# Tanh-gated cross-attention followed by a shared MLP and top-two mixture of experts

A Trainium2 kernel in raw Bass, and a series of changes to it. Each change is traced through the code, then its result is given.

Tokens stay in `xres`, 128 partitions by eight groups of 512 columns, and the first loop takes each group through normalisation, masked scores, the gated residual, a second normalisation, gate logits and the choice of two experts. The GpSimd queue scatters normalised rows into per-expert regions of `x_dram`. A second loop over `USED` row blocks loads them back, transposes them, multiplies by expert weights held in `w1_ring` and `w2`, and scatters gated results to `y_dram`. The vector engine adds the first-choice rows, the second-choice rows and the shared MLP into `xres`, and the sync queue stores each group. The engines run as separate instruction streams, ordered only by counted semaphores, and the eight PSUM banks are reused across phases under those counts.

## The inputs

The reference program's inputs, by name, type and shape:

~~~text
x: float32 [64, 64, 128]
ctx_1024: float32 [64, 64, 128]
g_xattn: float32 [1]
g_ffn: float32 [1]
L0_ffn_shared_w1: float32 [512, 128]
L0_ffn_shared_w2: float32 [128, 512]
L0_ffn_experts_w1: float32 [8, 512, 128]
L0_ffn_experts_w2: float32 [8, 128, 512]
L0_ffn_gate_w: float32 [8, 128]
~~~

## The kernel

This version passes the check below. Parts that the changes do not touch are left out, as marked.

~~~python
import concourse.bass as bass
from concourse import mybir
from contextlib import ExitStack
def flamingo_gated_moe(nc, xP, ctxT, g_both, sw1T, sw2T, w1T, w2T, gateT, outP):
    f32 = mybir.dt.float32
    bf16 = mybir.dt.bfloat16
    i32 = mybir.dt.int32
    u32 = mybir.dt.uint32
    ALU = mybir.AluOpType
    ACT = mybir.ActivationFunctionType
    AX = mybir.AxisListType.X
    ds = bass.ds
    P = 128
    S = 64
    D = 128
    T = xP.shape[1]
    H = sw1T.shape[1]
    E = gateT.shape[1]
    K = 2
    TILES = T // P
    HC = H // P
    G = 4
    GROUPS = TILES // G
    GW = G * D
    EPS = 1e-5
    PARTS = 2
    GB = 4
    GC = 6
    STAGES = 3
    STAGE_TILES = (K * GB * G, (GROUPS - GB) * G, (GROUPS - GB) * G)
    FIRST_TILES = STAGE_TILES[0] + STAGE_TILES[1]
    KINDS = 4
    SEGMENTS = KINDS * E
    USED = (K * T + E * (P - 1)) // P
    def whole_pairs(tiles):
        return -(-(tiles * P - E * (2 * P - 1)) // (2 * P))
    PAIRS = whole_pairs(FIRST_TILES)
    FULL = 2 * PAIRS
    EARLY = 2 * whole_pairs(STAGE_TILES[0])
    FIRST_DONE = FIRST_TILES + E - 1
    GC_DONE = FIRST_DONE + (GC - GB) * G
    SPARE = USED - K * TILES
    P_SHIFT = P.bit_length() - 1
    PADS = E + SPARE
    REGION = T + P
    RANKED = 8
    ID, TOP, AT = D, D + 1, D + 1 + RANKED
    ROW = AT + RANKED
    X_RING = 12
    W_RING = 8
    Y_RING = 12
    H_SLOTS = 6
    SET = 4
    X_SETS = 3
    T_AHEAD = 6
    COMBINE_AT = FIRST_DONE + 3
    UNITS = 2 * HC
    UNTIL = (7, 14, 20, 27, 33, 40, 46, 52)
    LEAD = ((52, 54), (54, 56), (57, 58), (59, 60))
    LAST = GROUPS - 1
    sets = [range(max(0, a), min(USED, a + SET)) for a in range(FULL % SET - SET, USED, SET)]
    SETS = len(sets)
    set_of = {b: s for s, blocks in enumerate(sets) for b in blocks}
    set_from = {blocks[0]: s for s, blocks in enumerate(sets)}
    WEIGHTS = PAIRS + USED - FULL
    def weights_of(b):
        return b // 2 if b < FULL else b - PAIRS
    def first_of(i):
        return 2 * i if i < PAIRS else i + PAIRS
    def last_with(b):
        return b | 1 if b < FULL else b
    UP_BANKS, Y_BANKS = ((1, 2), (1, 2, 5, 6)), ((3, 7), (3, 7, 4))
    def bank_of(b, banks):
        return banks[0][b % len(banks[0])] if b < EARLY else banks[1][(b - EARLY) % len(banks[1])]
    def earlier(b, banks):
        return max((a for a in range(b) if bank_of(a, banks) == bank_of(b, banks)), default=-1)
    def up_ahead(b):
        return 2 if b < EARLY else 3
    def units_before(b):
        return range(61 + 2 * b, 62 + 2 * b) if b < 2 else range(0)
    LOADS = ((0, 1), (1, 2), (2, 4), (4, 6), (6, 8))
    load_of = [next(i for i, (a, b) in enumerate(LOADS) if a <= g < b) for g in range(GROUPS)]
    stack = ExitStack()
    with stack:
        def sb(name, shape, dt=f32):
            return stack.enter_context(nc.sbuf_tensor(name, shape, dt))
        def sem(name):
            return stack.enter_context(nc.semaphore(name))
        x_dram = nc.dram_tensor("expert_rows", ((E + 1) * REGION, ROW), f32, kind="Internal").ap()
        y_dram = nc.dram_tensor("y_rows", (K * T + PADS * P, D), f32, kind="Internal").ap()
        y_by_token = [y_dram[k * T:(k + 1) * T, :].rearrange("(p c) d -> p (c d)", p=P) for k in range(K)]
        xres = sb("xres", [P, T])
        kT = sb("kT", [D, T])
        nT = sb("nT", [D, T])
        n = sb("n", [P, TILES, ROW])
        pad = sb("pad", [P, PADS, ROW])
        sw1 = sb("sw1", [D, H])
        sw2 = sb("sw2", [P, HC * D])
        w2 = sb("w2", [P, E * HC * D])
        w1_ring = sb("w1_ring", [D, W_RING, H])
        gT = sb("gT", [D, E])
        ident = sb("ident", [P, P])
        mask = sb("mask", [P, P])
        ident4 = sb("ident4", [P, G, P], bf16)
        before = sb("before", [P, P], bf16)
        not_before = sb("not_before", [P, P], bf16)
        ones = sb("ones", [P, P], bf16)
        expert_row = sb("expert_row", [P, E], u32)
        region_row = sb("region_row", [P, SEGMENTS - E])
        region_share = sb("region_share", [P, PARTS, E, G], bf16)
# ... lines 111 to 165 left out
        tanh_gap = sb("tanh_gap", [P, USED])
        gate = sb("gate", [P, USED])
        dest = sb("dest", [P, USED], i32)
        x_ring = sb("x_ring", [P, X_RING, ROW])
        xT = sb("xT", [D, X_SETS, SET * P])
        hT = sb("hT", [P, H_SLOTS, H])
        y = sb("y", [P, Y_RING, D])
        bank = [stack.enter_context(nc.psum_tensor(f"bank{i}", [P, 512], f32)) for i in range(8)]
        ps_s, ps_q, ps_n = bank[0], bank[1], bank[2]
        ps_logit, ps_pos = bank[3][:, 0:G * E], bank[3][:, G * E:(1 + PARTS) * G * E]
        ps_gc = bank[3][:, (1 + PARTS) * G * E:(1 + PARTS) * G * E + E]
        ps_early = bank[3][:, (1 + PARTS) * G * E + E:(1 + PARTS) * G * E + 2 * E]
        ps_so, ps_sup = [bank[4], bank[7]] * (GROUPS // 2), [bank[5], bank[6]]
        ps_last_sup, ps_last_so = [bank[1], bank[2], bank[5], bank[6]], bank[0]
        ps_x = bank[0]
        shared = kT
        second_rows = [nT[:, g * GW:(g + 1) * GW] for g in range(LAST)] + [q[:, 0]]
        consts_ready = sem("consts_ready")
        pool_steps = sem("pool_steps")
        g_in = sem("g_in")
        gT_in = sem("gT_in")
        x_in = [sem(f"x_in{i}") for i in range(len(LOADS))]
        ctx_in = [sem(f"ctx_in{i}") for i in range(len(LOADS))]
# ... lines 189 to 199 left out
        x1_done = sem("x1_done")
        stats2_part = sem("stats2_part")
        stats2_done = sem("stats2_done")
        rstd2_done = sem("rstd2_done")
        shift2_done = sem("shift2_done")
        pairs_done = sem("pairs_done")
        n_done = sem("n_done")
        nT_psum = sem("nT_psum")
        nT_done = sem("nT_done")
        logit_psum = sem("logit_psum")
        route = sem("route")
        top_done = sem("top_done")
        top_at_done = sem("top_at_done")
        so_far_done = sem("so_far_done")
        pos_psum = sem("pos_psum")
        pos_read = sem("pos_read")
        slots_done = sem("slots_done")
        x_scattered = [sem(f"x_scattered{h}") for h in range(STAGES)]
        count_psum = sem("count_psum")
# ... lines 219 to 230 left out
        scattered = [sem(f"scattered{j}") for j in range(Y_RING)]
        w1_in = [sem(f"w1_in{j}") for j in range(W_RING)]
        xT_psum = sem("xT_psum")
        xT_done = sem("xT_done")
        up_psum = sem("up_psum")
        hT_done = sem("hT_done")
        y_psum = sem("y_psum")
        y_done = sem("y_done")
        y_loaded = [[sem(f"y_loaded{k}_{g}") for g in range(GROUPS)] for k in range(K)]
        half_done = sem("half_done")
        out_done = sem("out_done")
        stored = sem("stored")
        def at_least(eng, semaphore, value):
            if value > 0:
                eng.wait_ge(semaphore, value)
        def last_of(s):
            return sets[s][-1] + 1
        def stage_of(g, k):
            return 0 if g < GB else 1 + k
        def ps_up(b):
            return bank[bank_of(b, UP_BANKS)]
        def ps_y(b):
            return bank[bank_of(b, Y_BANKS)][:, 0:D]
        def group(g):
            return slice(g * GW, (g + 1) * GW)
        def tile(g, t):
            return slice(g * GW + t * D, g * GW + (t + 1) * D)
        def in_range(g):
            return 0 <= g < GROUPS
        def first(g):
            return g, 1
        def second(g):
            return g + 2, 0
        def units_of(step):
            return range(UNTIL[step - 1] if step else 0, UNTIL[step])
        block = stack.enter_context(nc.Block())
        @block.sync
        def _(sp):
            for i, (a, b) in enumerate(LOADS):
                if i == 2:
                    sp.wait_ge(x_in[1], 16)
                sp.dma_start(xres[:, a * GW:b * GW], xP[:, a * GW:b * GW]).then_inc(x_in[i], 16)
                if i >= 2:
                    sp.dma_start(kT[:, a * GW:b * GW], ctxT[:, a * GW:b * GW]).then_inc(ctx_in[i], 16)
                if i == 2:
                    sp.dma_start(sw1[:, :], sw1T).then_inc(sw_in, 16)
                    sp.dma_start(sw2[:, :], sw2T).then_inc(sw_in, 16)
            for half in range(2):
                cols = slice(half * E * H // 2, (half + 1) * E * H // 2)
                sp.dma_start(w2[:, cols], w2T[:, cols]).then_inc(w2_in, 16)
            sp.wait_ge(consts_ready, 3)
            sp.dma_start(x_dram[E * REGION:E * REGION + SPARE * P, :].rearrange("(i p) d -> p i d", p=P), pad[:, E:, :]).then_inc(padded_out, 16)
            end_reg = [sp.alloc_register(f"sp_end{i}") for i in range(2)]
            weight_reg = [sp.alloc_register(f"sp_weight{i}") for i in range(2)]
            row_reg = [sp.alloc_register(f"sp_row{i}") for i in range(2)]
            def fill_end(e):
                sp.reg_load(end_reg[e % 2], end_row[0:1, e:e + 1])
                at = sp.snap(end_reg[e % 2], min_val=e * REGION, max_val=e * REGION + T)
                sp.dma_start(x_dram[ds(at, P), :], pad[:, e, :]).then_inc(padded_out, 16)
            def load_w1(i):
                slot_w = i % W_RING
                b = first_of(i)
                if b in (0, EARLY, FULL):
                    sp.wait_ge(tables_done, (0, EARLY, FULL).index(b) + 1)
                sp.reg_load(weight_reg[i % 2], weight_at[0:1, b:b + 1])
                at = sp.snap(weight_reg[i % 2], min_val=0, max_val=(E - 1) * H)
                at_least(sp, up_psum, last_with(first_of(i - W_RING)) + 1 if i >= W_RING else 0)
                sp.dma_start(w1_ring[:, slot_w], w1T[:, ds(at, H)]).then_inc(w1_in[slot_w], 16)
            def load_x(s):
                at_least(sp, xT_psum, s - X_SETS + 1)
                at_least(sp, gap_done, s - X_SETS + 1)
                for i, b in enumerate(sets[s]):
                    j = s % X_SETS * SET + i
                    sp.reg_load(row_reg[i % 2], row_at[0:1, b:b + 1])
                    at = sp.snap(row_reg[i % 2], min_val=0, max_val=E * REGION + (SPARE - 1) * P)
                    sp.dma_start(x_ring[:, j], x_dram[ds(at, P), :]).then_inc(x_loaded[j], 16)
            def y_complete(until):
                for j in range(Y_RING):
                    sp.wait_ge(scattered[j], 16 * len(range(j, until, Y_RING)))
            def load_y(k, g):
                sp.dma_start(second_rows[g] if k else kT[:, group(g)], y_by_token[k][:, group(g)]).then_inc(y_loaded[k][g], 16)
            def store(g):
                sp.wait_ge(out_done, g + 1)
                sp.dma_start(outP[:, group(g)], xres[:, group(g)]).then_inc(stored, 16)
# ... lines 315 to 322 left out
            for b in range(USED):
# ... lines 324 to 336 left out
                if b == COMBINE_AT:
                    sp.wait_ge(shared_done, LAST)
                    y_complete(FIRST_DONE)
                if b >= COMBINE_AT:
                    for k, g in early_y[2 * (b - COMBINE_AT):2 * (b - COMBINE_AT + 1)]:
                        load_y(k, g)
                if 0 <= b - COMBINE_AT - 6 < GB:
                    store(b - COMBINE_AT - 6)
                if b == GC_DONE + 3:
                    y_complete(GC_DONE)
                    for g in range(GB, GC):
                        load_y(1, g)
            for g in range(GB, GC):
                store(g)
            y_complete(USED)
            for g in range(GC, GROUPS):
                load_y(1, g)
            for g in range(GC, GROUPS):
                store(g)
            sp.wait_ge(stored, 16 * GROUPS)
        @block.gpsimd
        def _(pool):
            step = [0]
            def chained(instruction):
                step[0] += 1
                instruction.then_inc(pool_steps, 1)
                pool.wait_ge(pool_steps, step[0])
            chained(pool.memset(minus_half[:, :], -0.5))
            chained(pool.memset(ident[:, :], 0.0))
# ... lines 366 to 376 left out
            def norm(slot_kind, done):
                slot, kind = slot_kind
                chained(pool.tensor_tensor(rstd[:, slot, kind], var_eps[:, slot, kind], minus_half[:, :], ALU.pow))
                pool.tensor_tensor(shift[:, slot, kind], neg_mean[:, slot, kind], rstd[:, slot, kind], ALU.mult).then_inc(done, 1)
            def norm1(g):
                pool.wait_ge(stats1_done, g + 1)
                norm(first(g), shift1_done)
            def norm2(g):
                pool.wait_ge(stats2_done, g + 1)
                norm(second(g), shift2_done)
# ... lines 387 to 417 left out
            def scatter_x(g, t, k):
                i = g * G + t
                pool.indirect_dma_start(out=x_dram[:, :],
                                        out_offset=bass.IndirectOffsetOnAxis(ap=slot[:, i, k:k + 1], axis=0),
                                        in_=n[:, i, :], in_offset=None).then_inc(x_scattered[stage_of(g, k)], 16)
            def pause():
                chained(pool.memset(spacer[:, :], 0.0))
# ... lines 425 to 439 left out
            def scatter_y(b):
                j = b % Y_RING
                pool.wait_ge(y_done, b + 1)
                pool.indirect_dma_start(out=y_dram[:, :],
                                        out_offset=bass.IndirectOffsetOnAxis(ap=dest[:, b:b + 1], axis=0),
                                        in_=y[:, j], in_offset=None).then_inc(scattered[j], 16)
# ... lines 446 to 455 left out
        def _(act):
            act.dma_start(kT[:, 0:GW], ctxT[:, 0:GW]).then_inc(ctx_in[0], 16)
            act.dma_start(kT[:, GW:2 * GW], ctxT[:, GW:2 * GW]).then_inc(ctx_in[1], 16)
            act.dma_start(tanh_g[:, :], g_both).then_inc(g_in, 16)
            act.dma_start(gT[:, :], gateT).then_inc(gT_in, 16)
            act.preload_act_table(ACT.Silu)
            def centre_and_scale(g):
                slot, kind = first(g)
                if g < GROUPS // 2:
                    act.wait_ge(shift1_done, g + 1)
                else:
                    act.wait_ge(pairs_done, g // 2 - 1)
                at_least(act, attn_psum, g - 1)
                for t in range(G):
                    act.activation(q[:, g % 2, t * D:(t + 1) * D], xres[:, tile(g, t)], ACT.Identity,
                                   bias=shift[:, slot, kind, t:t + 1], scale=rstd[:, slot, kind, t:t + 1]).then_inc(q_done, 1)
            def normalise(g):
                slot, kind = second(g)
                if g < 2:
                    act.wait_ge(shift2_done, g + 1)
                else:
                    act.wait_ge(pairs_done, g // 2)
                for t in range(G):
                    act.activation(n[:, g * G + t, 0:D], xres[:, tile(g, t)], ACT.Identity,
                                   bias=shift[:, slot, kind, t:t + 1], scale=rstd[:, slot, kind, t:t + 1]).then_inc(n_done, 1)
            def evacuate_nT(g):
                act.wait_ge(nT_psum, g + 1)
                act.activation(nT[:, group(g)], ps_n[:, :], ACT.Copy).then_inc(nT_done, 1)
            def after_units(some):
                for u in some:
                    g, j = divmod(u, UNITS)
                    if j % 2 == 0 and in_range(g):
                        i = HC * g + j // 2
                        act.wait_ge(sup_psum, i + 1)
                        at_least(act, sdown_done, g - 1)
                        act.activation(sT[:, g % 2, j // 2], ps_sup[i % 2][:, :], ACT.Silu).then_inc(sT_done, 1)
                    if j == UNITS - 1 and in_range(g - 1):
                        act.wait_ge(sdown_done, g)
                        act.activation(shared[:, group(g - 1)], ps_so[g - 1][:, :], ACT.Copy, scale=tanh_g[:, 1:2])\
                            .then_inc(shared_out, 1)
            centre_and_scale(0)
            act.wait_ge(g_in, 16)
            act.activation(tanh_g[:, :], tanh_g[:, :], ACT.Tanh).then_inc(tanh_done, 1)
            act.wait_ge(tanh_done, 1)
            act.activation(half_g[:, :], tanh_g[:, 1:2], ACT.Copy, scale=0.5).then_inc(tanh_done, 1)
            act.wait_ge(tanh_done, 2)
            centre_and_scale(1)
            normalise(0)
            centre_and_scale(2)
            for s in range(GROUPS):
                evacuate_nT(s)
                some = units_of(s)
                if s % 2 == 0:
                    if s == 0:
                        normalise(1)
                    if in_range(s + 3):
                        centre_and_scale(s + 3)
                    after_units(some[:4])
                    if s > 0 and in_range(s + 1):
                        normalise(s + 1)
                else:
# ... lines 517 to 522 left out
            def set_gates(s):
                act.wait_ge(gap_done, s + 1)
                cols = slice(sets[s][0], last_of(s))
                act.activation(tanh_gap[:, cols], gap[:, cols], ACT.Tanh, scale=0.5).then_inc(gate_done, 1)
                act.wait_ge(gate_done, 2 * s + 1)
                act.activation(gate[:, cols], tanh_gap[:, cols], ACT.Identity, bias=half_g[:, :], scale=half_g[:, :])\
                    .then_inc(gate_done, 1)
            def silu(b):
                act.wait_ge(up_psum, b + 1)
                at_least(act, y_psum, last_with(b - H_SLOTS) + 1 if b >= H_SLOTS else 0)
                act.activation(hT[:, b % H_SLOTS], ps_up(b)[:, :], ACT.Silu).then_inc(hT_done, 1)
            def evacuate_y(b):
                act.wait_ge(y_psum, b + 1)
                at_least(act, scattered[b % Y_RING], 16 * (b // Y_RING))
                act.wait_ge(gate_done, 2 * (set_of[b] + 1))
                act.activation(y[:, b % Y_RING], ps_y(b), ACT.Copy, scale=gate[:, b:b + 1]).then_inc(y_done, 1)
            after_units(range(*LEAD[0]))
            after_units(range(*LEAD[1]))
# ... lines 541 to 544 left out
            for b in range(USED):
                if b in set_from:
                    set_gates(set_from[b])
                after_units(units_before(b))
                for a in range(b + up_ahead(b - 1), min(b + up_ahead(b) + 1, USED)):
                    silu(a)
                evacuate_y(b)
            act.wait_ge(sdown_done, LAST - 1)
            for c in range(HC):
                act.wait_ge(sup_psum, HC * LAST + c + 1)
                act.activation(sT[:, LAST % 2, c], ps_last_sup[c][:, :], ACT.Silu).then_inc(sT_done, 1)
        @block.vector
        def _(dve):
            step = [0]
            def chained(instruction):
                step[0] += 1
                instruction.then_inc(route, 1)
                dve.wait_ge(route, step[0])
            def mean_variance(g, slot_kind, which, part_done):
                slot, kind = slot_kind
                for t in range(G):
                    dve.bn_stats(stats[:, which, g % 2, t, :], xres[:, tile(g, t)]).then_inc(part_done, 1)
                dve.wait_ge(part_done, G * (2 * g + 1))
                for t in range(G):
                    dve.bn_aggr(mv[:, slot, kind, t, :], stats[:, which, g % 2, t, :]).then_inc(part_done, 1)
                dve.wait_ge(part_done, G * (2 * g + 2))
            def for_power(slot_kind):
                slot, kind = slot_kind
                dve.tensor_scalar(neg_mean[:, slot, kind], mv[:, slot, kind, :, 0], -1.0, None, ALU.mult)
                return dve.tensor_scalar(var_eps[:, slot, kind], mv[:, slot, kind, :, 1], EPS, None, ALU.add)
            def statistics1(g):
                dve.wait_ge(x_in[load_of[g]], 16)
                mean_variance(g, first(g), 0, stats1_part)
# ... lines 578 to 589 left out
            def mask_scores(g):
                if g == 0:
                    dve.wait_ge(consts_ready, 1)
                at_least(dve, attn_psum, g - 1)
                dve.wait_ge(s_psum, g + 1)
                dve.tensor_tensor(scores[:, g % 2].rearrange("p (t d) -> p t d", d=P),
                                  ps_s[:, :].rearrange("p (t d) -> p t d", d=P),
                                  mask[:, :].unsqueeze(1).to_broadcast([P, G, P]), ALU.mult).then_inc(scores_done, 1)
            def residual(g):
                if g == 0:
                    dve.wait_ge(tanh_done, 1)
                dve.wait_ge(attn_psum, g + 1)
                dve.scalar_tensor_tensor(out=xres[:, group(g)], in0=ps_q[:, :], scalar=tanh_g[:, 0:1],
                                         in1=xres[:, group(g)], op0=ALU.mult, op1=ALU.add).then_inc(x1_done, 1)
                dve.wait_ge(x1_done, g + 1)
                mean_variance(g, second(g), 1, stats2_part)
            def add_shared(g):
                dve.wait_ge(shared_out, g + 1)
                dve.tensor_tensor(xres[:, group(g)], xres[:, group(g)], shared[:, group(g)], ALU.add).then_inc(shared_done, 1)
            def choose(g):
                tiles = slice(g * G, (g + 1) * G)
                if g == 0:
                    dve.wait_ge(consts_ready, 2)
                dve.wait_ge(logit_psum, g + 1)
                for i in range(g * G, (g + 1) * G):
                    dve.max(out=n[:, i, TOP:TOP + RANKED], in_=ps_logit[:, i % G * E:(i % G + 1) * E]).then_inc(top_done, 1)
                dve.wait_ge(top_done, G * (g + 1))
                for i in range(g * G, (g + 1) * G):
                    dve.max_index(out=n[:, i, AT:AT + RANKED].bitcast(u32), in_max=n[:, i, TOP:TOP + RANKED],
                                  in_values=ps_logit[:, i % G * E:(i % G + 1) * E]).then_inc(top_at_done, 1)
                dve.wait_ge(top_at_done, G * (g + 1))
                chained(dve.tensor_tensor(pick[:, g],
                                          n[:, tiles, AT:AT + K].bitcast(u32).unsqueeze(3).to_broadcast([P, G, K, E]),
                                          expert_row[:, :].unsqueeze(1).unsqueeze(1).to_broadcast([P, G, K, E]),
                                          ALU.is_equal))
                apart = E if g < GB else PARTS * E
                if g < GB:
                    chained(dve.tensor_tensor(to_add[:, 0:E, 1:].rearrange("p e t -> p t e"), pick[:, g, :, 0], pick[:, g, :, 1],
                                              ALU.add))
# ... lines 629 to 635 left out
            def place(g):
# ... lines 637 to 647 left out
                else:
                    dve.tensor_tensor(placed[:, :, :, :].rearrange("p t k e -> p t (k e)"),
                                      pick[:, g].rearrange("p t k e -> p t (k e)"), at, ALU.mult).then_inc(pos_read, 1)
                dve.wait_ge(pos_read, g + 1)
                if g < GB:
                    dve.tensor_reduce(slot[:, tiles, :], placed[:, :, :, :], AX, ALU.max).then_inc(slots_done, 1)
                else:
                    dve.tensor_reduce(slot[:, tiles, 0], placed[:, :, 0, :], AX, ALU.max).then_inc(slots_done, 1)
                    chained(dve.tensor_reduce(second_at[:, (g - GB) * G:(g - GB + 1) * G], placed[:, :, 1, :], AX, ALU.max))
            def count_rows():
                dve.wait_ge(count_psum, 1)
                dve.tensor_copy(count[:, :], ps_pos[:, 0:PARTS * E]).then_inc(count_read, 1)
                dve.wait_ge(count_read, 1)
            def place_second():
                chained(dve.tensor_tensor(offset_at[:, :, :], pick[:, GB:, :, 1, :].rearrange("p g t e -> p (g t) e"),
                                          count[:, 0:E].unsqueeze(1).to_broadcast([P, (GROUPS - GB) * G, E]), ALU.mult))
                chained(dve.tensor_reduce(offset[:, :], offset_at[:, :, :], AX, ALU.add))
                dve.tensor_tensor(slot[:, GB * G:, 1], second_at[:, :], offset[:, :], ALU.add).then_inc(slots_done, 1)
            def whole_blocks(segments, shift):
                chained(dve.tensor_scalar(rows_i[:, segments], rows_i[:, segments], shift, shift, ALU.logical_shift_right,
                                          ALU.logical_shift_left))
                chained(dve.tensor_copy(rows[:, segments], rows_i[:, segments]))
# ... lines 670 to 688 left out
            def tables_early():
                dve.wait_ge(consts_ready, 3)
                chained(dve.tensor_copy(rows_i[:, 0:E], count_early[:, :]))
                whole_blocks(slice(0, E), P_SHIFT + 1)
                chained(dve.tensor_scalar(gain[:, 0:E], rows[:, 0:E], -1.0, float(REGION), ALU.mult, ALU.add))
                chained(dve.tensor_tensor_scan(upto[:, 0:E], ones_s[:, 0:E], rows[:, 0:E], 0.0, ALU.mult, ALU.add))
                look_up(0, EARLY, E, None)
            def early_rows():
                chained(dve.tensor_scalar(capped[:, 1:], upto[:, 0:E], float(EARLY * P), None, ALU.min))
                chained(dve.tensor_tensor(taken[:, :], capped[:, 1:], capped[:, 0:E], ALU.subtract))
                chained(dve.tensor_scalar(base[:, :], taken[:, 0:1], -float(EARLY * P), None, ALU.add))
                chained(dve.tensor_tensor(starts[:, 0:E], region_row[:, 0:E], taken[:, :], ALU.add))
# ... lines 701 to 708 left out
            def region_ends():
                first, total = slice(0, E), slice(2 * E, 3 * E)
                chained(dve.tensor_copy(until[:, first], count[:, 0:E]))
                chained(dve.tensor_tensor(until[:, E:2 * E], count[:, 0:E], count_gc[:, :], ALU.add))
                chained(dve.tensor_tensor(until[:, total], count[:, 0:E], count[:, E:], ALU.add))
                dve.tensor_tensor(end_row[:, :], until[0:1, total], region_row[0:1, 0:E], ALU.add).then_inc(end_row_done, 1)
# ... lines 715 to 742 left out
            for s in range(GROUPS):
# ... lines 744 to 753 left out
                else:
                    if in_range(s + 2):
                        residual(s + 2)
                    if in_range(s + 1):
                        norms(slice(s + 3, s + 5), slice(0, 2) if in_range(s + 3) else slice(0, 1)).then_inc(pairs_done, 1)
                    choose(s)
                    if in_range(s + 3):
# ... lines 761 to 764 left out
            def evacuate_xT(s):
# ... lines 766 to 772 left out
                chained(dve.tensor_tensor(margin[:, cols], x_ring[:, ring, TOP], x_ring[:, ring, TOP + 1], ALU.subtract))
                chained(dve.scalar_tensor_tensor(out=dest[:, cols], in0=is_second[:, cols], scalar=float(T),
                                                 in1=x_ring[:, ring, ID], op0=ALU.mult, op1=ALU.add))
                chained(dve.tensor_scalar(side[:, cols], is_second[:, cols], -2.0, 1.0, ALU.mult, ALU.add))
                dve.tensor_tensor(gap[:, cols], side[:, cols], margin[:, cols], ALU.mult).then_inc(gap_done, 1)
            def add_first(g):
                dve.wait_ge(y_loaded[0][g], 16)
                dve.tensor_tensor(xres[:, group(g)], xres[:, group(g)], kT[:, group(g)], ALU.add).then_inc(half_done, 1)
            def add_second(g):
                dve.wait_ge(half_done, g + 1 + (g == LAST))
                dve.wait_ge(y_loaded[1][g], 16)
                dve.tensor_tensor(xres[:, group(g)], xres[:, group(g)], second_rows[g], ALU.add).then_inc(out_done, 1)
            for b in range(-T_AHEAD, USED):
                if b + T_AHEAD in set_from:
                    evacuate_xT(set_from[b + T_AHEAD])
                    if set_from[b + T_AHEAD] == 1:
                        count_rows()
                        early_rows()
                        tables_full()
                        place_second()
                        region_ends()
                    if set_from[b + T_AHEAD] == X_SETS:
                        tables_rest()
                    if 0 <= set_from[b + T_AHEAD] - 2 < LAST:
                        add_shared(set_from[b + T_AHEAD] - 2)
                if COMBINE_AT + 3 <= b < COMBINE_AT + 3 + GB:
                    add_first(b - COMBINE_AT - 3)
                    add_second(b - COMBINE_AT - 3)
            def add_last_shared():
                dve.wait_ge(sdown_done, GROUPS)
                dve.wait_ge(half_done, GROUPS)
                dve.scalar_tensor_tensor(out=xres[:, group(LAST)], in0=ps_last_so[:, :], scalar=tanh_g[:, 1:2],
                                         in1=xres[:, group(LAST)], op0=ALU.mult, op1=ALU.add).then_inc(half_done, 1)
            for g in range(GB, GROUPS):
                add_first(g)
            for g in range(GB, LAST):
                add_second(g)
            add_last_shared()
            add_second(LAST)
        @block.tensor
        def _(pe):
            def score(g):
                pe.wait_ge(ctx_in[load_of[g]], 16)
                if g == 0:
                    pe.wait_ge(consts_ready, 1)
                at_least(pe, scores_done, g)
                pe.matmul(ps_s[:, :], ident4[:, 0], ident4[:, :, :].rearrange("p t d -> p (t d)"), start=True, stop=False,
                          skip_group_check=True)
                for t in range(G):
                    k_t = kT[:, tile(g, t)]
                    last = pe.matmul(ps_s[:, t * P:(t + 1) * P], k_t, k_t, start=False, stop=(t == G - 1),
                                     skip_group_check=True)
                last.then_inc(s_psum, 1)
            def apply_scores(g):
                pe.wait_ge(scores_done, g + 1)
                at_least(pe, x1_done, g)
                for t in range(G):
                    pe.wait_ge(q_done, G * g + t + 1)
                    cols = slice(t * P, (t + 1) * P)
                    last = pe.matmul(ps_q[:, cols], scores[:, g % 2, cols], q[:, g % 2, cols], start=True, stop=True)
                last.then_inc(attn_psum, 1)
            def transpose_n(g):
                at_least(pe, nT_done, g)
                for t in range(G):
                    pe.wait_ge(n_done, G * g + t + 1)
                    last = pe.transpose(ps_n[:, t * P:(t + 1) * P], n[:, g * G + t, 0:D], ident[:, :])
                last.then_inc(nT_psum, 1)
            def logits(g):
                if g == 0:
                    pe.wait_ge(gT_in, 16)
                pe.wait_ge(nT_done, g + 1)
                at_least(pe, pos_read, g)
                for t in range(G):
                    last = pe.matmul(ps_logit[:, t * E:(t + 1) * E], nT[:, tile(g, t)], gT[:, :], start=True, stop=True)
                last.then_inc(logit_psum, 1)
            def positions(g):
                if g == 0:
                    pe.wait_ge(consts_ready, 2)
                pe.wait_ge(so_far_done, g + 1)
                apart = E if g < GB else PARTS * E
                out = ps_pos[:, 0:apart * G].rearrange("p (e t) -> p e t", t=G)
                pe.matmul(out, before[:, :], so_far[:, 0:apart, 1:], start=True, stop=False)
                pe.matmul(out, not_before[:, :], so_far[:, 0:apart, 0:G], start=False, stop=False)
                share = region_share[:, :, :, :].rearrange("p a e t -> p (a e) t")[:, 0:apart]
                last = pe.matmul(out, ones[:, :], share, start=False, stop=True)
                if g == GB - 1:
                    last = pe.matmul(ps_early, ones[:, :], so_far[:, 0:E, G], start=True, stop=True)
                if g == GC - 1:
                    last = pe.matmul(ps_gc, ones[:, :], so_far[:, E:, G], start=True, stop=True)
                last.then_inc(pos_psum, 1)
            def counts():
                pe.wait_ge(pos_read, GROUPS)
                pe.matmul(ps_pos[:, 0:PARTS * E], ones[:, :], so_far[:, :, G], start=True, stop=True)\
                    .then_inc(count_psum, 1)
            def shared_units(some):
                for u in some:
                    g, j = divmod(u, UNITS)
                    if j % 2 == 0 and in_range(g):
                        i = HC * g + j // 2
                        if i == 0:
                            pe.wait_ge(sw_in, 32)
                        at_least(pe, sT_done, i - 1)
                        pe.matmul(ps_sup[i % 2][:, :], sw1[:, j // 2 * P:(j // 2 + 1) * P], nT[:, group(g)],
                                  start=True, stop=True).then_inc(sup_psum, 1)
                    if j % 2 == 1 and in_range(g - 1):
                        t = j // 2
                        cols = slice(t * P, (t + 1) * P)
                        pe.wait_ge(sT_done, HC * g)
                        at_least(pe, shared_out, g - 2)
                        for c in range(HC):
                            last = pe.matmul(ps_so[g - 1][:, cols], sT[:, (g - 1) % 2, c, cols], sw2[:, c * D:(c + 1) * D],
                                             start=(c == 0), stop=(c == HC - 1))
                        if t == G - 1:
                            last.then_inc(sdown_done, 1)
            def keep_warm(times):
                for _ in range(times):
                    pe.matmul(ps_so[0][:, :], warm[:, 0:P], warm[:, :], start=True, stop=True)
# ... lines 890 to 899 left out
            for s in range(GROUPS):
                some = units_of(s)
                if s % 2 == 1 and in_range(s + 2):
                    apply_scores(s + 2)
                transpose_n(s)
                if s == 0:
                    keep_warm(4)
                elif in_range(s + 3):
                    score(s + 3)
                else:
                    shared_units(some[:1])
                logits(s)
                if s == 0:
                    score(3)
                rest = some if in_range(s + 3) else some[1:]
                if s % 2 == 0 and in_range(s + 2):
                    apply_scores(s + 2)
                early = 7 if s % 2 == 1 and in_range(s + 2) else 3
                shared_units(rest[:early])
                positions(s)
                if s == GROUPS - 1:
                    shared_units(rest[early:early + 2])
                    counts()
                    shared_units(rest[early + 2:])
                else:
                    shared_units(rest[early:])
            def transpose_rows(s):
# ... lines 927 to 929 left out
                for i, b in enumerate(sets[s]):
# ... lines 931 to 933 left out
                    last = pe.transpose(ps_x[:, i * P:(i + 1) * P], x_ring[:, j, 0:D], ident[:, :])
                last.then_inc(xT_psum, 1)
            weight_reg = [pe.alloc_register(f"pe_weight{i}") for i in range(4)]
            def set_weights(b):
                pe.reg_load(weight_reg[b % 4], weight_at[0:1, b:b + 1])
            def up(b):
# ... lines 940 to 947 left out
                elif bank_of(b, UP_BANKS) == 2:
                    pe.wait_ge(nT_done, GROUPS)
                else:
                    pe.wait_ge(sT_done, HC * LAST)
                i = first_of(w) - sets[s][0]
                width = 2 * P if b < FULL else P
# ... lines 954 to 959 left out
            def hidden(b, c):
                if b < FULL:
                    at = (c % (HC // 2)) * 2 * P + (b % 2) * P
                    return hT[:, (b - b % 2 + c // (HC // 2)) % H_SLOTS, at:at + P]
                return hT[:, b % H_SLOTS, c * P:(c + 1) * P]
            def down(b):
# ... lines 966 to 971 left out
                elif bank_of(b, Y_BANKS) == 7:
                    pe.wait_ge(shared_out, LAST - 1)
                else:
                    pe.wait_ge(shared_out, LAST)
                for c in range(HC):
                    last = pe.matmul(ps_y(b), hidden(b, c), w2[:, ds(at + c * D, D)],
                                     start=(c == 0), stop=(c == HC - 1))
                last.then_inc(y_psum, 1)
            pe.wait_ge(w2_in, 32)
            pe.wait_ge(tables_done, 1)
# ... lines 982 to 1000 left out
                shared_units(units_before(b))
                for a in range(b + up_ahead(b - 1), min(b + up_ahead(b) + 1, USED)):
                    up(a)
                down(b)
            pe.wait_ge(hT_done, USED)
            for c in range(HC):
                pe.matmul(ps_last_sup[c][:, :], sw1[:, c * P:(c + 1) * P], nT[:, group(LAST)], start=True, stop=True)\
                    .then_inc(sup_psum, 1)
            pe.wait_ge(xT_done, SETS)
            pe.wait_ge(sT_done, HC * GROUPS)
            for t in range(G):
                cols = slice(t * P, (t + 1) * P)
                for c in range(HC):
                    last = pe.matmul(ps_last_so[:, cols], sT[:, LAST % 2, c, cols], sw2[:, c * D:(c + 1) * D],
                                     start=(c == 0), stop=(c == HC - 1))
            last.then_inc(sdown_done, 1)
def kernel(**inputs):
    import numpy as np
    import concourse.bacc as bacc
    from concourse.bass_utils import run_bass_kernel_spmd
    P = 128
    x = np.asarray(inputs["x"])
    B, S, D = x.shape
    T = B * S
    w1, w2 = np.asarray(inputs["L0_ffn_experts_w1"]), np.asarray(inputs["L0_ffn_experts_w2"])
    sw1, sw2 = np.asarray(inputs["L0_ffn_shared_w1"]), np.asarray(inputs["L0_ffn_shared_w2"])
    E, H, _ = w1.shape
    laid_out = {
        "xP": x.reshape(T // P, P, D).transpose(1, 0, 2).reshape(P, T),
        "ctxT": np.asarray(inputs["ctx_1024"]).reshape(T, D).T,
        "g_both": np.broadcast_to(np.stack([np.asarray(inputs["g_xattn"])[0], np.asarray(inputs["g_ffn"])[0]]), (P, 2)),
        "sw1T": sw1.T,
        "sw2T": sw2.reshape(D, H // P, P).transpose(2, 1, 0).reshape(P, H),
        "w1T": w1.transpose(2, 0, 1).reshape(D, E * H),
        "w2T": w2.reshape(E, D, H // P, P).transpose(3, 0, 2, 1).reshape(P, E * H),
        "gateT": np.asarray(inputs["L0_ffn_gate_w"]).T,
    }
    nc = bacc.Bacc("TRN2", target_bir_lowering=False, num_devices=1)
    arrays, args = {}, []
    for name, a in laid_out.items():
        a = np.ascontiguousarray(a)
        arrays[f"in_{name}"] = a
        args.append(nc.dram_tensor(f"in_{name}", a.shape, mybir.dt.from_np(a.dtype), kind="ExternalInput").ap())
    out = nc.dram_tensor("out", (P, T), mybir.dt.float32, kind="ExternalOutput").ap()
    flamingo_gated_moe(nc, *args, out)
    r = run_bass_kernel_spmd(nc, [arrays], core_ids=[0])
    return r.results[0]["out"].reshape(P, T // P, D).transpose(1, 0, 2).reshape(B, S, D)
~~~

## The check

Each version is built for the chip and then run in the instruction-level simulator with its race detector on. The run must end, and the outputs must be finite and agree with the reference within bounds. A version can fail by a data race (a PSUM bank conflict among them), a semaphore race, a deadlock, NaN or inf, wrong values, a read of memory that it has not written, or a refusal by the build. The simulator fills memory that was never written with NaN and refuses most reads of bytes that still belong to an earlier tile.

## Change 1, to the kernel above

~~~diff
--- before.py
+++ after.py
@@ -779,7 +779,7 @@
                 dve.wait_ge(y_loaded[0][g], 16)
                 dve.tensor_tensor(xres[:, group(g)], xres[:, group(g)], kT[:, group(g)], ALU.add).then_inc(half_done, 1)
             def add_second(g):
-                dve.wait_ge(half_done, g + 1 + (g == LAST))
+                dve.wait_ge(half_done, g + 1)
                 dve.wait_ge(y_loaded[1][g], 16)
                 dve.tensor_tensor(xres[:, group(g)], xres[:, group(g)], second_rows[g], ALU.add).then_inc(out_done, 1)
             for b in range(-T_AHEAD, USED):
~~~

The change makes `add_second` wait for `half_done` at `g + 1` for every group, dropping the extra count it asked for when `g` is `LAST`. Two things are to be checked: whether `half_done` at `g + 1` covers `add_first(g)` for each group below `LAST`, and whether `add_second(LAST)` reads `xres[:, group(LAST)]` only after the write of `add_last_shared` has completed.

`half_done` gains one for each `add_first(g)`, and the vector engine issues those in the order of `g`. That engine is a strict FIFO, so count `g + 1` means that `add_first(g)` has finished. For groups 0 to 6 the dropped term was 0, so their waits keep their value and still cover the earlier write of `xres[:, group(g)]`.

`LOADS` ends at group 8, so `LAST` is 7. `add_last_shared()` waits for `half_done` at 8, writes `xres[:, group(LAST)]` and raises the count to 9. `add_second(LAST)` is issued straight after it and now waits for 8, a value that `add_last_shared` had to see before it started. Its other wait, `y_loaded[1][g]`, follows a DMA that does not depend on that sum.

The Trainium skill's page "VectorE: DVE Perf Modes" states that program order alone does not make a same-engine read after write safe. `add_second(LAST)` can read `xres[:, group(LAST)]` while `add_last_shared` is still writing it, which is a race.

Verdict: it fails with a data race.

Result: the version failed with a data race.

~~~text
RaceCondition: Single-core race (core 0)
READ(xres) without proper synchronization with prior op WRITE(xres) which is DVE instruction #499, but this READ is only synchronized with DVE instructions through #497.
Prior Instruction I-3449 : DVE TensorScalarPtr wait:S[half_done]>=8 out=[dt.float32@xres_set+3584:[[4096, 128], [1, 512]]] in=[dt.float32@bank0_set:[[512, 128], [1, 512]], dt.float32@tanh_g_set+1:[[2, 128], [1, 1]], dt.float32@xres_set+3584:[[4096, 128], [1, 512]]] op0=AluOpType.mult reverse0=False op1=AluOpType.add reverse1=False apply_transpose=False is_tensor_scalar_addr=False is_scalar_tensor_tensor=True is_tensor_tensor_scan=False negate_second_output=False  update:S[half_done]++1
[cut]
~~~

## Change 2, to the kernel above

~~~diff
--- before.py
+++ after.py
@@ -176,7 +176,7 @@
         ps_gc = bank[3][:, (1 + PARTS) * G * E:(1 + PARTS) * G * E + E]
         ps_early = bank[3][:, (1 + PARTS) * G * E + E:(1 + PARTS) * G * E + 2 * E]
         ps_so, ps_sup = [bank[4], bank[7]] * (GROUPS // 2), [bank[5], bank[6]]
-        ps_last_sup, ps_last_so = [bank[1], bank[2], bank[5], bank[6]], bank[0]
+        ps_last_sup, ps_last_so = [bank[1], bank[2], bank[5], bank[6]], [bank[0], bank[1]]
         ps_x = bank[0]
         shared = kT
         second_rows = [nT[:, g * GW:(g + 1) * GW] for g in range(LAST)] + [q[:, 0]]
@@ -237,6 +237,8 @@
         y_psum = sem("y_psum")
         y_done = sem("y_done")
         y_loaded = [[sem(f"y_loaded{k}_{g}") for g in range(GROUPS)] for k in range(K)]
+        last_y_loaded = [sem(f"last_y_loaded{half}") for half in range(2)]
+        last_added = sem("last_added")
         half_done = sem("half_done")
         out_done = sem("out_done")
         stored = sem("stored")
@@ -255,6 +257,10 @@
             return slice(g * GW, (g + 1) * GW)
         def tile(g, t):
             return slice(g * GW + t * D, g * GW + (t + 1) * D)
+        def half_cols(half):
+            return slice(half * GW // 2, (half + 1) * GW // 2)
+        def last_cols(half):
+            return slice(LAST * GW + half * GW // 2, LAST * GW + (half + 1) * GW // 2)
         def in_range(g):
             return 0 <= g < GROUPS
         def first(g):
@@ -349,11 +355,14 @@
             for g in range(GB, GC):
                 store(g)
             y_complete(USED)
-            for g in range(GC, GROUPS):
+            sp.dma_start(second_rows[LAST][:, half_cols(0)], y_by_token[1][:, last_cols(0)]).then_inc(last_y_loaded[0], 16)
+            for g in range(GC, LAST):
                 load_y(1, g)
-            for g in range(GC, GROUPS):
+            for g in range(GC, LAST):
                 store(g)
-            sp.wait_ge(stored, 16 * GROUPS)
+            sp.wait_ge(last_added, 2)
+            sp.dma_start(outP[:, last_cols(1)], xres[:, last_cols(1)]).then_inc(stored, 16)
+            sp.wait_ge(stored, 16 * (GROUPS + 1))
         @block.gpsimd
         def _(pool):
             step = [0]
@@ -553,6 +562,11 @@
             for c in range(HC):
                 act.wait_ge(sup_psum, HC * LAST + c + 1)
                 act.activation(sT[:, LAST % 2, c], ps_last_sup[c][:, :], ACT.Silu).then_inc(sT_done, 1)
+            for j in range(Y_RING):
+                act.wait_ge(scattered[j], 16 * len(range(j, USED, Y_RING)))
+            act.dma_start(second_rows[LAST][:, half_cols(1)], y_by_token[1][:, last_cols(1)]).then_inc(last_y_loaded[1], 16)
+            act.wait_ge(last_added, 1)
+            act.dma_start(outP[:, last_cols(0)], xres[:, last_cols(0)]).then_inc(stored, 16)
         @block.vector
         def _(dve):
             step = [0]
@@ -798,17 +812,26 @@
                 if COMBINE_AT + 3 <= b < COMBINE_AT + 3 + GB:
                     add_first(b - COMBINE_AT - 3)
                     add_second(b - COMBINE_AT - 3)
-            def add_last_shared():
-                dve.wait_ge(sdown_done, GROUPS)
-                dve.wait_ge(half_done, GROUPS)
-                dve.scalar_tensor_tensor(out=xres[:, group(LAST)], in0=ps_last_so[:, :], scalar=tanh_g[:, 1:2],
-                                         in1=xres[:, group(LAST)], op0=ALU.mult, op1=ALU.add).then_inc(half_done, 1)
+            def add_last_half(half):
+                cols = last_cols(half)
+                dve.wait_ge(last_y_loaded[half], 16)
+                dve.wait_ge(half_done, GROUPS + half)
+                dve.tensor_tensor(xres[:, cols], xres[:, cols], second_rows[LAST][:, half_cols(half)], ALU.add)\
+                    .then_inc(half_done, 1)
+            def add_last_shared(half):
+                cols = last_cols(half)
+                dve.wait_ge(half_done, GROUPS + 1 + half)
+                dve.wait_ge(sdown_done, GROUPS + half)
+                dve.scalar_tensor_tensor(out=xres[:, cols], in0=ps_last_so[half][:, half_cols(half)], scalar=tanh_g[:, 1:2],
+                                         in1=xres[:, cols], op0=ALU.mult, op1=ALU.add).then_inc(last_added, 1)
             for g in range(GB, GROUPS):
                 add_first(g)
             for g in range(GB, LAST):
                 add_second(g)
-            add_last_shared()
-            add_second(LAST)
+            add_last_half(0)
+            add_last_half(1)
+            add_last_shared(0)
+            add_last_shared(1)
         @block.tensor
         def _(pe):
             def score(g):
@@ -1007,13 +1030,16 @@
                 pe.matmul(ps_last_sup[c][:, :], sw1[:, c * P:(c + 1) * P], nT[:, group(LAST)], start=True, stop=True)\
                     .then_inc(sup_psum, 1)
             pe.wait_ge(xT_done, SETS)
-            pe.wait_ge(sT_done, HC * GROUPS)
             for t in range(G):
+                half = t // (G // 2)
                 cols = slice(t * P, (t + 1) * P)
                 for c in range(HC):
-                    last = pe.matmul(ps_last_so[:, cols], sT[:, LAST % 2, c, cols], sw2[:, c * D:(c + 1) * D],
+                    if t == 0:
+                        pe.wait_ge(sT_done, HC * LAST + c + 1)
+                    last = pe.matmul(ps_last_so[half][:, cols], sT[:, LAST % 2, c, cols], sw2[:, c * D:(c + 1) * D],
                                      start=(c == 0), stop=(c == HC - 1))
-            last.then_inc(sdown_done, 1)
+                if t % (G // 2) == G // 2 - 1:
+                    last.then_inc(sdown_done, 1)
 def kernel(**inputs):
     import numpy as np
     import concourse.bacc as bacc
~~~

The change splits the last group's second-row load, additions, shared down product and store into two halves, sharing the DMAs between two queues. Two things are to be checked: whether every read of `bank[1]` as `ps_last_sup[0]` ends before `ps_last_so[1]` is written there, and whether the counts of `half_done`, `sdown_done`, `last_added` and `stored` order each half's additions and store.

The four matmuls into `ps_last_sup` use banks 1, 2, 5 and 6. The scalar engine reads them in that order, raising `sT_done` from 28 to 32, and 29 follows its read of bank 1. At `t == 0` the tensor engine waits for `HC * LAST + c + 1`, which is 29 to 32, and there it writes only `ps_last_so[0]`, bank 0. This loop first writes bank 1 at `t` of 2, after the wait for 32.

Eight `add_first` calls bring `half_done` to 8. `add_last_half(0)` waits for 8 and makes 9; `add_last_half(1)` waits for 9 and makes 10. The two `add_last_shared` calls wait for 9 and 10, so each follows the addition on its own columns. `sdown_done` stands at 7 after groups 0 to 6. The matmuls of `t` 1 make it 8 and those of `t` 3 make it 9, the two values of `GROUPS + half`.

Each half's store waits for `last_added` at 1 or 2. Seven whole stores and two halves raise `stored` by 144, which is `16 * (GROUPS + 1)`.

Verdict: it passes the check.

Result: the version passed the check.

## Change 3, on top of change 2

~~~diff
--- before.py
+++ after.py
@@ -793,7 +793,7 @@
                 dve.wait_ge(y_loaded[0][g], 16)
                 dve.tensor_tensor(xres[:, group(g)], xres[:, group(g)], kT[:, group(g)], ALU.add).then_inc(half_done, 1)
             def add_second(g):
-                dve.wait_ge(half_done, g + 1 + (g == LAST))
+                dve.wait_ge(half_done, g + 1)
                 dve.wait_ge(y_loaded[1][g], 16)
                 dve.tensor_tensor(xres[:, group(g)], xres[:, group(g)], second_rows[g], ALU.add).then_inc(out_done, 1)
             for b in range(-T_AHEAD, USED):
@@ -821,7 +821,7 @@
             def add_last_shared(half):
                 cols = last_cols(half)
                 dve.wait_ge(half_done, GROUPS + 1 + half)
-                dve.wait_ge(sdown_done, GROUPS + half)
+                dve.wait_ge(sdown_done, LAST + half)
                 dve.scalar_tensor_tensor(out=xres[:, cols], in0=ps_last_so[half][:, half_cols(half)], scalar=tanh_g[:, 1:2],
                                          in1=xres[:, cols], op0=ALU.mult, op1=ALU.add).then_inc(last_added, 1)
             for g in range(GB, GROUPS):
~~~

The change drops the extra `half_done` count for `LAST` in `add_second` and lowers the `sdown_done` wait in `add_last_shared` from `GROUPS + half` to `LAST + half`. Two things are to be checked: whether every remaining call of `add_second` waits for its own `add_first`, and whether `sdown_done` at `LAST + half` implies that the matmuls into `ps_last_so[half]` have finished.

In the version it starts from, `add_second` is called for groups 0 to 3 in the loop over `b` and for `range(GB, LAST)`, groups 4 to 6. `(g == LAST)` is 0 for all of them, so each still waits for `g + 1`, the count its own `add_first(g)` brings.

`shared_units` raises `sdown_done` once per group, at `t == G - 1`, so 7 means that group 6 is done. The matmuls into `ps_last_so[0]` come later and make 8; those into `ps_last_so[1]` make 9. `add_last_shared(0)` now waits for 7, a count reached before these matmuls write bank 0. No other wait closes the gap: `last_y_loaded[1]` follows `sup_psum` at 32, which covers nothing past the `ps_last_sup` matmuls ahead of them.

The vector engine can read bank 0 while the tensor engine writes it. The Trainium skill's page "PSUM — Partial Sum Buffer" calls this a collision that the hardware does not arbitrate. `add_last_shared(1)` has the same fault, 8 in place of 9, but half 0 is issued first.

Verdict: it fails with a data race.

Result: the version failed with a data race.

~~~text
PsumBankConflict: PSUM bank conflict (core 0): DVE READ(bank0) and the earlier PE WRITE(bank0) both use PSUM bank 0, partitions 0-31, and nothing orders them: the earlier instruction is PE instruction #914 and engine DVE is only synchronized with PE instructions through #906. Two engines may not access one 2048-byte PSUM bank within the same 32-partition quadrant at the same time, reads included and whether or not their bytes overlap (here partitions 0-127 on PE and 0-127 on DVE): the bank is one single-ported RAM per partition and the hardware does not arbitrate. On trn2 the NEFF runs to completion and NRT reports TRAINIUM_NC_ERROR_TYPE_PSUM_COLLISION (NRT_EXEC_COMPLETED_WITH_ERR, code 1004), a colliding read can return corrupted data and a colliding Activation or DVE write is mostly dropped; measured for every pairing of a PE write, an Activation read or write and a DVE read or write in one block, clean across quadrants and across banks. Order the two with a semaphore wait, or put them on different banks. (neuron-cc's scheduler fences such pairs, in a pass concourse does not run; Tile serializes the accesses to each PSUM bank.)
[cut]
~~~

## Change 4, to the kernel above

This one passes the check and is taken as given; later changes start from it.

~~~diff
--- before.py
+++ after.py
@@ -15,7 +15,8 @@
     D = 128
     T = xP.shape[1]
     H = sw1T.shape[1]
-    E = gateT.shape[1]
+    E = w1T.shape[1] // H
+    STRIP = gateT.shape[1]
     K = 2
     TILES = T // P
     HC = H // P
@@ -98,7 +99,8 @@
         sw2 = sb("sw2", [P, HC * D])
         w2 = sb("w2", [P, E * HC * D])
         w1_ring = sb("w1_ring", [D, W_RING, H])
-        gT = sb("gT", [D, E])
+        gT = sb("gT", [D, STRIP])
+        strips = sb("strips", [P, P])
         ident = sb("ident", [P, P])
         mask = sb("mask", [P, P])
         ident4 = sb("ident4", [P, G, P], bf16)
@@ -172,7 +174,8 @@
         y = sb("y", [P, Y_RING, D])
         bank = [stack.enter_context(nc.psum_tensor(f"bank{i}", [P, 512], f32)) for i in range(8)]
         ps_s, ps_q, ps_n = bank[0], bank[1], bank[2]
-        ps_logit, ps_pos = bank[3][:, 0:G * E], bank[3][:, G * E:(1 + PARTS) * G * E]
+        ps_logit, ps_pos = bank[3][:, 3 * P:3 * P + G * STRIP], bank[3][:, G * E:(1 + PARTS) * G * E]
+        ps_strips = bank[2][:, 0:P]
         ps_gc = bank[3][:, (1 + PARTS) * G * E:(1 + PARTS) * G * E + E]
         ps_early = bank[3][:, (1 + PARTS) * G * E + E:(1 + PARTS) * G * E + 2 * E]
         ps_so, ps_sup = [bank[4], bank[7]] * (GROUPS // 2), [bank[5], bank[6]]
@@ -206,6 +209,8 @@
         n_done = sem("n_done")
         nT_psum = sem("nT_psum")
         nT_done = sem("nT_done")
+        strips_psum = sem("strips_psum")
+        strips_done = sem("strips_done")
         logit_psum = sem("logit_psum")
         route = sem("route")
         top_done = sem("top_done")
@@ -481,6 +486,10 @@
             def evacuate_nT(g):
                 act.wait_ge(nT_psum, g + 1)
                 act.activation(nT[:, group(g)], ps_n[:, :], ACT.Copy).then_inc(nT_done, 1)
+            def evacuate_strips(g):
+                act.wait_ge(strips_psum, g + 1)
+                at_least(act, logit_psum, g)
+                act.activation(strips[:, :], ps_strips, ACT.Copy).then_inc(strips_done, 1)
             def after_units(some):
                 for u in some:
                     g, j = divmod(u, UNITS)
@@ -504,6 +513,7 @@
             centre_and_scale(2)
             for s in range(GROUPS):
                 evacuate_nT(s)
+                evacuate_strips(s)
                 some = units_of(s)
                 if s % 2 == 0:
                     if s == 0:
@@ -612,11 +622,11 @@
                     dve.wait_ge(consts_ready, 2)
                 dve.wait_ge(logit_psum, g + 1)
                 for i in range(g * G, (g + 1) * G):
-                    dve.max(out=n[:, i, TOP:TOP + RANKED], in_=ps_logit[:, i % G * E:(i % G + 1) * E]).then_inc(top_done, 1)
+                    dve.max(out=n[:, i, TOP:TOP + RANKED], in_=ps_logit[:, i % G * STRIP:i % G * STRIP + E]).then_inc(top_done, 1)
                 dve.wait_ge(top_done, G * (g + 1))
                 for i in range(g * G, (g + 1) * G):
                     dve.max_index(out=n[:, i, AT:AT + RANKED].bitcast(u32), in_max=n[:, i, TOP:TOP + RANKED],
-                                  in_values=ps_logit[:, i % G * E:(i % G + 1) * E]).then_inc(top_at_done, 1)
+                                  in_values=ps_logit[:, i % G * STRIP:i % G * STRIP + E]).then_inc(top_at_done, 1)
                 dve.wait_ge(top_at_done, G * (g + 1))
                 chained(dve.tensor_tensor(pick[:, g],
                                           n[:, tiles, AT:AT + K].bitcast(u32).unsqueeze(3).to_broadcast([P, G, K, E]),
@@ -832,19 +842,22 @@
                     last = pe.matmul(ps_q[:, cols], scores[:, g % 2, cols], q[:, g % 2, cols], start=True, stop=True)
                 last.then_inc(attn_psum, 1)
             def transpose_n(g):
-                at_least(pe, nT_done, g)
+                at_least(pe, strips_done, g)
                 for t in range(G):
                     pe.wait_ge(n_done, G * g + t + 1)
                     last = pe.transpose(ps_n[:, t * P:(t + 1) * P], n[:, g * G + t, 0:D], ident[:, :])
                 last.then_inc(nT_psum, 1)
-            def logits(g):
+            def logit_strips(g):
                 if g == 0:
                     pe.wait_ge(gT_in, 16)
                 pe.wait_ge(nT_done, g + 1)
+                for t in range(G):
+                    last = pe.matmul(ps_strips[t * STRIP:(t + 1) * STRIP, :], gT[:, :], nT[:, tile(g, t)], start=True, stop=True)
+                last.then_inc(strips_psum, 1)
+            def logits(g):
+                pe.wait_ge(strips_done, g + 1)
                 at_least(pe, pos_read, g)
-                for t in range(G):
-                    last = pe.matmul(ps_logit[:, t * E:(t + 1) * E], nT[:, tile(g, t)], gT[:, :], start=True, stop=True)
-                last.then_inc(logit_psum, 1)
+                pe.transpose(ps_logit, strips[:, :], ident[:, :]).then_inc(logit_psum, 1)
             def positions(g):
                 if g == 0:
                     pe.wait_ge(consts_ready, 2)
@@ -908,13 +921,19 @@
                     score(s + 3)
                 else:
                     shared_units(some[:1])
-                logits(s)
+                logit_strips(s)
                 if s == 0:
                     score(3)
+                    logits(s)
                 rest = some if in_range(s + 3) else some[1:]
                 if s % 2 == 0 and in_range(s + 2):
                     apply_scores(s + 2)
-                early = 7 if s % 2 == 1 and in_range(s + 2) else 3
+                elif s % 2 == 1:
+                    shared_units(rest[:1])
+                    rest = rest[1:]
+                if s > 0:
+                    logits(s)
+                early = 6 if s % 2 == 1 and in_range(s + 2) else 3 - s % 2
                 shared_units(rest[:early])
                 positions(s)
                 if s == GROUPS - 1:
@@ -1033,7 +1052,7 @@
         "sw2T": sw2.reshape(D, H // P, P).transpose(2, 1, 0).reshape(P, H),
         "w1T": w1.transpose(2, 0, 1).reshape(D, E * H),
         "w2T": w2.reshape(E, D, H // P, P).transpose(3, 0, 2, 1).reshape(P, E * H),
-        "gateT": np.asarray(inputs["L0_ffn_gate_w"]).T,
+        "gateT": np.pad(np.asarray(inputs["L0_ffn_gate_w"]), ((0, P // 4 - E), (0, 0))).T,
     }
     nc = bacc.Bacc("TRN2", target_bir_lowering=False, num_devices=1)
     arrays, args = {}, []
~~~

## Change 5, on top of change 4

~~~diff
--- before.py
+++ after.py
@@ -622,7 +622,7 @@
                     dve.wait_ge(consts_ready, 2)
                 dve.wait_ge(logit_psum, g + 1)
                 for i in range(g * G, (g + 1) * G):
-                    dve.max(out=n[:, i, TOP:TOP + RANKED], in_=ps_logit[:, i % G * STRIP:i % G * STRIP + E]).then_inc(top_done, 1)
+                    dve.max(out=n[:, i, TOP:TOP + RANKED], in_=ps_logit[:, i % G * E:(i % G + 1) * E]).then_inc(top_done, 1)
                 dve.wait_ge(top_done, G * (g + 1))
                 for i in range(g * G, (g + 1) * G):
                     dve.max_index(out=n[:, i, AT:AT + RANKED].bitcast(u32), in_max=n[:, i, TOP:TOP + RANKED],
~~~

The change makes `dve.max` in `choose` slice `ps_logit` at a step of `E` columns per tile instead of `STRIP`, leaving `dve.max_index` as it was. Two things are to be checked: whether the columns that `dve.max` reads hold the `E` logits of tile `i`, and whether the values in `in_max` occur among the `in_values` that `dve.max_index` searches.

`logits` transposes `strips` into `ps_logit`, so tile `t` of a group has its E logits from column `t * STRIP`, with `STRIP` 32. The columns from `t * STRIP + E` hold zeros, from the padding that `np.pad` puts into `gateT`. `dve.max` now starts at `t * E`. Only tile 0 agrees; for E up to 16, tile 1 reads columns E to 2E − 1, all padding of strip 0, and writes eight zeros at `TOP`.

`dve.max_index` still searches columns 32 to 31 + E, tile 1's real logits, where those zeros do not occur. No position from 0 to E − 1 answers the search, so `ALU.is_equal` against `expert_row` leaves `pick` zero for all 128 tokens.

`place` takes the maximum of `placed`, `pick` times a position, so `slot` is 0 for all of them. `scatter_x(0, 1, 0)` sends its rows to row 0 of `x_dram`, the start of expert 0's region, which tile 0's scatter also fills. `scatter_x` waits on no `x_scattered` count, and sharing a queue does not order two DMAs' writes to the same row, so the writes race.

Verdict: it fails with a data race.

Result: the version failed with a data race.

~~~text
RaceCondition: Single-core race (core 0)
WRITE(expert_rows) without proper synchronization with prior op WRITE(expert_rows) that updates x_scattered0 to 16, but this WRITE only waited on x_scattered0 >= 0. Both are SDMA packets (numbered per (queue, engine) ring, over the whole run, in the order their producers registered them): prior is packet #0 on SWDGE queue 0 (qPoolDynamic) engine 1; current is packets on SWDGE queue 0 (qPoolDynamic) engines 0,1,2,3,4,5,6,7,8,9,10,11,12,13,14,15 (#2 on engine 0): one is a single packet on engine 1 and the other is sprayed over several engines, of which that one is not known to move, alone, the b [cut]
[cut]
~~~
